# A change to a kernel

A Trainium2 kernel in Tile for eight cores. Each change is traced through the code before it is run; then its result is given, and at the end why.

## The inputs

From the reference program:

~~~python
kernel_name = 'mk_prb_d1_jaxref_r8_ec6bf3'
_drawn_inputs = setup_float32
def setup_float32(seed: int=0):
    np.random.seed(seed)
    _w = jnp.asarray
    def _L0_attn_setup():
        import jax, jax.numpy as jnp
        import numpy as np
        import math
        EMB = 128
        HEADS = 16
        B, S = (2, 256)
        key = jax.random.key(0)
        k_x, k_wq, k_bq, k_wu, k_bu = jax.random.split(key, 5)
        lim = 1.0 / math.sqrt(EMB)
        x = jax.random.normal(k_x, (B, S, EMB), dtype=jnp.float32)
        wq = jax.random.uniform(k_wq, (EMB, EMB), jnp.float32, -lim, lim)
        bq = jax.random.uniform(k_bq, (EMB,), jnp.float32, -lim, lim)
        wu = jax.random.uniform(k_wu, (EMB, EMB), jnp.float32, -lim, lim)
        bu = jax.random.uniform(k_bu, (EMB,), jnp.float32, -lim, lim)
        return {'x': x, 'wq': wq, 'bq': bq, 'wu': wu, 'bu': bu}
    _L0_attn_in = _L0_attn_setup()
    def _L0_ffn_setup():
        import jax, jax.numpy as jnp
        import numpy as np
        D_IN, D_HID = (128, 512)
        def _ternary(key, shape):
            return jax.random.randint(key, shape, -1, 2).astype(jnp.float32)
        def _tlin(x, w, s):
            return jnp.einsum('bsi,oi->bso', x, w) * s
        key = jax.random.key(0)
        ks = jax.random.split(key, 12)
        inv = lambda fan: 1.0 / np.sqrt(fan).astype(np.float32)
        return {'x': jax.random.normal(ks[0], (4, 256, D_IN), dtype=jnp.float32), 'w1_w': _ternary(ks[1], (D_HID, D_IN)), 'w1_s': jax.random.uniform(ks[2], (D_HID,), dtype=jnp.float32) * inv(D_IN), 'w2_w': _ternary(ks[3], (D_HID, D_IN)), 'w2_s': jax.random.uniform(ks[4], (D_HID,), dtype=jnp.float32) * inv(D_IN), 'h1_w': _ternary(ks[5], (D_HID, D_HID)), 'h1_s': jax.random.uniform(ks[6], (D_HID,), dtype=jnp.float32) * inv(D_HID), 'h2_w': _ternary(ks[7], (D_HID, D_HID)), 'h2_s': jax.random.uniform(ks[8], (D_HID,), dtype=jnp.float32) * inv(D_HID), 'w3_w': _ternary(ks[9], (D_IN, D_HID)), 'w3_s': jax.random.uniform(ks[10], (D_IN,), dtype=jnp.float32) * inv(D_HID)}
    _L0_ffn_in = _L0_ffn_setup()
    _d = {'L0_attn_x': _L0_attn_in['x'], 'L0_attn_wq': _L0_attn_in['wq'], 'L0_attn_bq': _L0_attn_in['bq'], 'L0_attn_wu': _L0_attn_in['wu'], 'L0_attn_bu': _L0_attn_in['bu'], 'L0_ffn_w1_w': _L0_ffn_in['w1_w'], 'L0_ffn_w1_s': _L0_ffn_in['w1_s'], 'L0_ffn_w2_w': _L0_ffn_in['w2_w'], 'L0_ffn_w2_s': _L0_ffn_in['w2_s'], 'L0_ffn_h1_w': _L0_ffn_in['h1_w'], 'L0_ffn_h1_s': _L0_ffn_in['h1_s'], 'L0_ffn_h2_w': _L0_ffn_in['h2_w'], 'L0_ffn_h2_s': _L0_ffn_in['h2_s'], 'L0_ffn_w3_w': _L0_ffn_in['w3_w'], 'L0_ffn_w3_s': _L0_ffn_in['w3_s']}
    _x0 = _d['L0_attn_x']
    _d['L0_attn_x'] = jax.random.normal(jax.random.fold_in(jax.random.key(0), 1), (32, 256, 128), dtype=_x0.dtype)
    del _x0
    return _d
def setup_float32(seed=0):
    import zlib
    import numpy as np
    out = dict(_drawn_inputs(seed))
    spreads = {}
    factors = {}
    for name, (base, spread) in spreads.items():
        noise = np.random.default_rng([zlib.crc32(name.encode()), seed]).standard_normal(out[name].shape)
        drawn = base * np.exp(spread * noise) if base else spread * noise
        out[name] = jnp.asarray(drawn.astype(out[name].dtype))
    for name, factor in factors.items():
        out[name] = (out[name] * factor).astype(out[name].dtype)
    return out
def setup_inputs():
    return {k: jnp.asarray(v).astype(jnp.bfloat16) for k, v in setup_float32(0).items()}
~~~

## The kernel

This version passes the check below.

~~~python
from contextlib import ExitStack
from concourse import mybir
from concourse.masks import make_identity
from concourse.replica_groups import get_cc_xor_peer_info
F32 = mybir.dt.float32
BF = mybir.dt.bfloat16
AF = mybir.ActivationFunctionType
OP = mybir.AluOpType
AX = mybir.AxisListType
ET = mybir.EngineType
def input_shard_spec():
    return {"L0_attn_x": (("core_a", "core_b", "hbm"), None, None)}
def kernel(tc, ins, outs):
    with ExitStack() as st:
        _body(tc, ins, outs, st)
def _body(tc, ins, outs, st):
    nc = tc.nc
    out = outs[0]
    x_d = ins["L0_attn_x"]
    sb = st.enter_context(tc.sbuf_pool(name="sb", bufs=1))
    pp = st.enter_context(tc.sbuf_pool(name="pp", bufs=3))
    early = st.enter_context(ExitStack())
    psS = early.enter_context(tc.psum_pool(name="psS", bufs=3))
    psM = early.enter_context(tc.psum_pool(name="psM", bufs=2))
    st.enter_context(tc.manual_schedule(engines={ET.PE, ET.Activation, ET.DVE, ET.SP, ET.Pool}))
    def sbt(name, shape, dt=BF):
        return sb.tile(shape, dt, name=name)
    def big():
        return psS.tile([128, 2, 512], F32, name="S")
    def bank():
        return psM.tile([128, 512], F32, name="M")
    cur = [None, 2]
    evac = []
    def flush():
        for f in evac:
            f()
        evac.clear()
        cur[1] = 2
    def slot():
        if cur[1] == 2:
            flush()
            cur[:] = bank(), 1
            return cur[0][:, 0:256]
        cur[1] = 2
        return cur[0][:, 256:512]
    def full():
        flush()
        return bank()
    xs = sbt("xs", [128, 4, 2, 128])
    xv = x_d.rearrange("b (p a) e -> p b a e", a=2)
    nc.sync.dma_start(out=xs[:, 0:2], in_=xv[:, 0:2])
    nc.scalar.dma_start(out=xs[:, 2:4], in_=xv[:, 2:4])
    zz = sbt("zz", [128, 512])
    nc.vector.memset(zz[:], 0.0)
    bq4 = sbt("bq4", [128, 16])
    nc.vector.memset(bq4[:], 0.0)
    eps = sbt("eps", [128, 1], F32)
    nc.vector.memset(eps[:], 1e-5)
    scr = sbt("scr", [128, 2], F32)
    nc.scalar.activation(out=scr[:, 0:1], in_=eps[:], func=AF.Sqrt)
    wqz = sbt("wqz", [128, 16, 32])
    nc.vector.memset(wqz[:], 0.0)
    wqn = sbt("wqn", [128, 128])
    nc.scalar.dma_start(out=wqn[:], in_=ins["L0_attn_wq"][:, :])
    def tload(name, kc, n):
        t = sbt(name + "_t", [128, kc, n])
        for ci in range(kc):
            nc.sync.dma_start_transpose(out=t[:, ci, :], in_=ins[name][:, 128 * ci:128 * ci + 128])
        return t
    def bload(name, n):
        t = sbt(name + "_b", [128, n])
        nc.sync.dma_start(out=t[:], in_=ins[name].rearrange("(o e) -> o e", o=1).to_broadcast([128, n]))
        return t
    w1b = bload("L0_ffn_w1_s", 512)
    w1r = tload("L0_ffn_w1_w", 1, 512)
    w2b = bload("L0_ffn_w2_s", 512)
    w2r = tload("L0_ffn_w2_w", 1, 512)
    h1b = bload("L0_ffn_h1_s", 512)
    h1r = tload("L0_ffn_h1_w", 4, 512)
    bub = bload("L0_attn_bu", 128)
    wun = sbt("wun", [128, 128])
    nc.sync.dma_start(out=wun[:], in_=ins["L0_attn_wu"][:, :])
    h2b = bload("L0_ffn_h2_s", 512)
    h2r = tload("L0_ffn_h2_w", 4, 512)
    s3b = bload("L0_ffn_w3_s", 128)
    w3r = tload("L0_ffn_w3_w", 4, 128)
    ident = sbt("ident", [128, 128])
    make_identity(nc, ident[:])
    I32 = sbt("I32", [128, 4, 8])
    nc.gpsimd.tensor_copy(I32[:], ident[:].rearrange("p (x q) -> p x q", x=4)[:, :, 0:8])
    bqT = ins["L0_attn_bq"].rearrange("(j d) -> d j", d=8)
    for r in range(4):
        nc.gpsimd.dma_start(out=bq4[32 * r:32 * r + 8, :], in_=bqT)
    w1T = sbt("w1T", [128, 1, 512])
    w2T = sbt("w2T", [128, 1, 512])
    h1T = sbt("h1T", [128, 4, 512])
    h2T = sbt("h2T", [128, 4, 512])
    w3T = sbt("w3T", [128, 4, 128])
    def wscale(o, i, b, ci):
        nc.gpsimd.tensor_tensor(out=o[:, ci], in0=i[:, ci], in1=b[:], op=OP.mult)
    wt = big()
    def warm(n):
        for _ in range(n):
            nc.tensor.matmul(wt[:, 0, :], lhsT=zz[:, 0:128], rhs=zz[:], start=True, stop=True, skip_group_check=True)
    st6 = sbt("st6", [128, 8, 6], F32)
    mv = sbt("mv", [128, 8, 2], F32)
    sd = sbt("sd", [128, 8], F32)
    rstd = sbt("rstd", [128, 8], F32)
    xn = sbt("xn", [128, 8, 128])
    xT = sbt("xT", [128, 1024])
    def stats(i):
        nc.vector.bn_stats(out=st6[:, i, :], in_=xs[:, i // 2, i % 2, :])
    def aggr(hf):
        for i in range(4 * hf, 4 * hf + 4):
            nc.vector.bn_aggr(out=mv[:, i, :], in_=st6[:, i, :])
    def rs(hf):
        s4 = slice(4 * hf, 4 * hf + 4)
        nc.vector.reciprocal(out=rstd[:, s4], in_=sd[:, s4])
    def sq(hf):
        s4 = slice(4 * hf, 4 * hf + 4)
        nc.scalar.activation(out=sd[:, s4], in_=mv[:, s4, 1], func=AF.Sqrt, bias=eps[:, 0:1])
    def nrm_v(i):
        nc.vector.tensor_scalar(out=xn[:, i, :], in0=xs[:, i // 2, i % 2, :], scalar1=mv[:, i, 0:1],
                                scalar2=rstd[:, i:i + 1], op0=OP.subtract, op1=OP.mult)
    def nrm_p(i):
        nc.gpsimd.tensor_scalar(out=xn[:, i, :], in0=xs[:, i // 2, i % 2, :], scalar1=mv[:, i, 0:1],
                                scalar2=rstd[:, i:i + 1], op0=OP.subtract, op1=OP.mult)
    def tr_mm(tv, srcs):
        for q, sr in enumerate(srcs):
            nc.tensor.transpose(tv[:, q * 128:q * 128 + 128], sr, ident[:])
    def bf(ap):
        return ap.bitcast(BF)
    wqt = bf(wt[:, 1, :])[:, 0:128]
    xc = bf(bank()[:])
    Vsb = sbt("Vsb", [128, 16, 2, 4, 9])
    wur = sbt("wur", [128, 2, 4, 2, 2, 8])
    resid = sbt("resid", [128, 8, 128], F32)
    res2 = sbt("res2", [128, 8, 128], F32)
    ones = sbt("ones", [128, 1])
    On = sbt("On", [128, 16, 4, 2, 2, 8])
    nc.gpsimd.memset(Vsb[:, :, :, :, 8:9], 1.0)
    nc.gpsimd.memset(ones[:], 1.0)
    warm(7)
    tr_mm(wqt, [wqn[:]])
    for i in range(4):
        stats(i)
    aggr(0)
    sq(0)
    nc.scalar.copy(wqz[:, :, 0:8], wqt.rearrange("p (j d) -> p j d", d=8))
    for i in range(4, 8):
        stats(i)
    rs(0)
    aggr(1)
    sq(1)
    nc.scalar.activation(out=scr[:, 1:2], in_=eps[:], func=AF.Exp)
    wscale(w1T, w1r, w1b, 0)
    for i in range(4):
        nrm_v(i)
    rs(1)
    nrm_p(7)
    nrm_v(4)
    warm(3)
    tr_mm(xc[:, 0:512], [xn[:, i, :] for i in range(4)])
    nc.vector.tensor_copy(xT[:, 0:512], xc[:, 0:512])
    nrm_v(5)
    nrm_v(6)
    wscale(w2T, w2r, w2b, 0)
    for ci in range(4):
        wscale(h1T, h1r, h1b, ci)
    nc.gpsimd.memset(On[:, :, :, 1], 0.0)
    def pool_late():
        wv = wun[:].rearrange("e (h b j d) -> e h j b d", h=2, b=4, j=2)
        for h in range(2):
            for jj in range(2):
                nc.gpsimd.tensor_copy(wur[:, jj, :, :, h], wv[:, h, jj].rearrange("e b (o d) -> e b o d", o=1).to_broadcast([128, 4, 2, 8]))
        nc.gpsimd.tensor_tensor(out=resid[:], in0=xs[:].rearrange("p b a e -> p (b a) e"),
                                in1=bub[:].rearrange("p (o e) -> p o e", o=1).to_broadcast([128, 8, 128]), op=OP.add)
    KX = sbt("KX", [128, 16, 16, 16])
    sil = sbt("sil", [128, 4, 1024])
    hT = sbt("hT", [128, 4, 1024])
    def q_mm(pv, y0, j0, n):
        for jj in range(n):
            for r in range(4):
                nc.tensor.matmul(pv[32 * r:32 * r + 32, jj].rearrange("k y (a q) -> k y a q", a=2), lhsT=wqz[:, j0 + jj, :],
                                 rhs=xT[:, 64 * y0:64 * y0 + 256].rearrange("k (a y r q) -> k r y a q", a=2, y=4, r=4)[:, r],
                                 start=True, stop=True, skip_group_check=True)
    def q_ev(pv, y0, ya, ny, j0, n):
        nc.vector.tensor_tensor(out=KX[:, y0 + ya:y0 + ya + ny, j0:j0 + n].rearrange("k y j q -> k j y q"), in0=pv[:, :, ya:ya + ny],
                                in1=bq4[:, j0:j0 + n].rearrange("k (j o q) -> k j o q", o=1, q=1).to_broadcast([128, n, ny, 16]), op=OP.add)
    def q_pair(k, jh):
        pv = full()[:].rearrange("k (j y q) -> k j y q", j=8, y=4)
        q_mm(pv, 4 * k, 8 * jh, 8)
        evac.append(lambda: q_ev(pv, 4 * k, 0, 4, 8 * jh, 8))
    th = [sbt("th%d" % i, [128, 2, 512], F32) for i in range(2)]
    def a_mm(u, ps):
        nc.tensor.matmul(ps, lhsT=w1T[:, 0, 128 * (u % 4):128 * (u % 4) + 128], rhs=xT[:, 512 * (u // 4):512 * (u // 4) + 512],
                         start=True, stop=True, skip_group_check=True)
    def a_act(u, n, ps):
        nc.scalar.activation(out=th[u // 2 % 2][:, u % 2:u % 2 + n], in_=ps, func=AF.Tanh, scale=0.5)
    def a_ev(u, n, ps):
        nc.vector.scalar_tensor_tensor(out=sil[:, u % 4:u % 4 + n, 512 * (u // 4):512 * (u // 4) + 512], in0=th[u // 2 % 2][:, u % 2:u % 2 + n],
                                       scalar=1.0, in1=ps, op0=OP.add, op1=OP.mult)
    def b_pair(k, h):
        cs = slice(256 * k, 256 * k + 256)
        ps = full()
        for i in range(2):
            c = 2 * h + i
            nc.tensor.matmul(ps[:, 256 * i:256 * i + 256], lhsT=w2T[:, 0, 128 * c:128 * c + 128], rhs=xT[:, cs],
                             start=True, stop=True, skip_group_check=True)
        evac.append(lambda: nc.vector.tensor_tensor(out=hT[:, 2 * h:2 * h + 2, cs], in0=ps[:].rearrange("p (c q) -> p c q", c=2),
                                                    in1=sil[:, 2 * h:2 * h + 2, cs], op=OP.mult))
    def v_piece(y4):
        ps = slot()
        for y in range(4):
            for h in range(2):
                o = (2 * y + h) * 32
                nc.tensor.matmul(ps[:, o:o + 32], lhsT=KX[:, y4 + y, 8 * h:8 * h + 8].rearrange("k j q -> k (j q)"),
                                 rhs=I32[:].rearrange("p x i -> p (x i)"), start=True, stop=True, skip_group_check=True)
        def ev():
            nc.vector.tensor_copy(Vsb[:, y4:y4 + 4, :, :, 0:8].rearrange("p y h x i -> p (y h x) i"),
                                  ps.rearrange("p (k i) -> p k i", i=8))
        evac.append(ev)
    SC = 1.0 / (128.0 ** 0.5)
    OT = sbt("OT", [128, 4, 16, 4, 8])
    rec = sbt("rec", [128, 16, 8], F32)
    okm = sbt("okm", [128, 16, 8])
    pre = sbt("pre", [128, 4, 1024])
    g1 = sbt("g1", [128, 4, 1024])
    g2 = sbt("g2", [128, 4, 1024])
    Ps = {}
    nxt = [None]
    def idle(n, w=512):
        if nxt[0] is None:
            nxt[0] = big()
        for _ in range(n):
            nc.tensor.matmul(nxt[0][:, 0, 0:w], lhsT=zz[:, 0:128], rhs=zz[:, 0:w], start=True, stop=True, skip_group_check=True)
    def fill(y):
        Ss = [nxt[0] if nxt[0] is not None else big(), big()]
        nxt[0] = None
        for h in range(2):
            for r in range(4):
                nc.tensor.matmul(Ss[r // 2][:, r % 2, 256 * h:256 * h + 256],
                                 lhsT=KX[32 * r:32 * r + 32, y, 8 * h:8 * h + 8].rearrange("k j q -> k (j q)"),
                                 rhs=KX[32 * r:32 * r + 32, y].rearrange("k j q -> k (j q)"), start=True, stop=True, skip_group_check=True)
        P = pp.tile([128, 4, 2, 256], BF, name="P")
        Ps[y] = (P, Ss)
    def expo(y, rp):
        P, Ss = Ps[y]
        nc.scalar.activation(out=P[:, 2 * rp:2 * rp + 2].rearrange("p r h q -> p (r h q)"), in_=Ss[rp][:].rearrange("p r q -> p (r q)"),
                             func=AF.Exp, scale=SC)
    Oe = sbt("Oe", [128, 16, 72], F32)
    def av_mm(po, P, y):
        pov = po.rearrange("p (k i) -> p k i", i=9)
        for r in range(4):
            for hq in range(2):
                for h in range(2):
                    nc.tensor.matmul(pov[:, 2 * r + hq, :], lhsT=P[:, r, h, 128 * hq:128 * hq + 128],
                                     rhs=Vsb[:, y, h, r, :], start=h == 0, stop=h == 1, skip_group_check=True)
    def av(y):
        P, _ = Ps[y]
        ps = slot()
        av_mm(ps[:, 0:72], P, y)
        evac.append(lambda: nc.vector.tensor_copy(Oe[:, y, :], ps[:, 0:72]))
    def norm_a(y0, n, eng):
        pk = Oe[:, y0:y0 + n].rearrange("p y (s h i) -> p (y s) h i", s=4, h=2)
        rk = rec[:, y0:y0 + n].rearrange("p y (s h) -> p (y s) h", s=4)
        nc.vector.reciprocal(out=rk, in_=pk[:, :, :, 8])
        nc.vector.tensor_scalar(out=okm[:, y0:y0 + n].rearrange("p y (s h) -> p (y s) h", s=4), in0=pk[:, :, :, 8],
                                scalar1=1e30, scalar2=None, op0=OP.is_le)
        eng.tensor_tensor(out=On[:, y0:y0 + n, :, 0].rearrange("p y s h d -> p (y s) h d"), in0=pk[:, :, :, 0:8],
                          in1=rk.rearrange("p s (h o) -> p s h o", o=1).to_broadcast([128, 4 * n, 2, 8]), op=OP.mult)
    def norm_b(y0, n):
        nc.vector.transpose(out=OT[:, :, y0:y0 + n].rearrange("p k y r q -> p (y r) k q"),
                            in_=On[:, y0:y0 + n].rearrange("p y r z h d -> p (y r) (z h d)"))
    def h1_mm(ps, k, co):
        cs = slice(256 * k, 256 * k + 256)
        for ci in range(4):
            nc.tensor.matmul(ps, lhsT=h1T[:, ci, 128 * co:128 * co + 128], rhs=hT[:, ci, cs], start=ci == 0, stop=ci == 3, skip_group_check=True)
    def h1_piece(k, co):
        ps = slot()
        h1_mm(ps, k, co)
        evac.append(lambda: nc.vector.tensor_copy(pre[:, co, 256 * k:256 * k + 256], ps))
    def h1_pair(k, h):
        ps = full()
        for i in range(2):
            h1_mm(ps[:, 256 * i:256 * i + 256], k, 2 * h + i)
        evac.append(lambda: nc.vector.tensor_copy(pre[:, 2 * h:2 * h + 2, 256 * k:256 * k + 256], ps[:].rearrange("p (c q) -> p c q", c=2)))
    wuT = sbt("wuT", [128, 2, 128])
    def wu_tr():
        ps = slot()
        for k in range(2):
            nc.tensor.matmul(ps[:, k * 128:k * 128 + 128], lhsT=wur[:, k].rearrange("e b z h d -> e (b z h d)"), rhs=ident[:],
                             start=True, stop=True, skip_group_check=True)
        evac.append(lambda: nc.vector.tensor_copy(wuT[:], ps.rearrange("p (k e) -> p k e", k=2)))
    def wu_mm(k, ps):
        for a in range(2):
            for jj in range(2):
                nc.tensor.matmul(ps[:, 128 * a:128 * a + 128], lhsT=OT[:, 2 * jj + a, 4 * k:4 * k + 4].rearrange("p y r q -> p (y r q)"),
                                 rhs=wuT[:, jj, :], start=jj == 0, stop=jj == 1, skip_group_check=True)
        return lambda: nc.vector.tensor_tensor(out=res2[:, 2 * k:2 * k + 2], in0=ps.rearrange("p (a e) -> p a e", a=2),
                                               in1=resid[:, 2 * k:2 * k + 2], op=OP.add)
    def wu_piece(k):
        evac.append(wu_mm(k, slot()))
    aps = [bank()[:], bank()[:]]
    for u in range(2):
        a_mm(u, aps[u])
        a_act(u, 1, aps[u].rearrange("p (o q) -> p o q", o=1))
    tq = big()
    q0 = tq[:].rearrange("k t (j y q) -> k (t j) y q", j=8, y=4)
    q_mm(q0, 0, 0, 16)
    q_ev(q0, 0, 0, 2, 0, 16)
    ab = big()
    for u in (2, 3):
        a_mm(u, ab[:, u - 2, :])
    a_act(2, 2, ab[:])
    xb = bf(wt[:, 1, :])
    tr_mm(xb[:, 512:1024], [xn[:, i, :] for i in range(4, 8)])
    nc.vector.tensor_copy(xT[:, 512:1024], xb[:, 512:1024])
    q_ev(q0, 0, 2, 2, 0, 16)
    a_ev(2, 2, ab[:])
    for u in range(2):
        a_ev(u, 1, aps[u].rearrange("p (o q) -> p o q", o=1))
    fill(0)
    L = lambda f, *a: (lambda: f(*a))
    H = [L(h1_piece, n // 4, n % 4) for n in range(16)]
    HH = [L(h1_pair, n // 2, n % 2) for n in range(8)]
    BB = [L(b_pair, n // 2, n % 2) for n in range(8)]
    QQ = [L(q_pair, n // 2, n % 2) for n in range(8)]
    V = [L(v_piece, 4 * k) for k in range(4)]
    W = [L(wu_piece, k) for k in range(4)]
    jobs = [[V[0], BB[0]],
            [QQ[2], BB[1]],
            [H[0], QQ[3]],
            [H[1], BB[2]],
            [V[1], H[2], BB[3]],
            [H[3], QQ[4]],
            [H[4], QQ[5]],
            [H[5], BB[4]],
            [V[2], H[6], BB[5]],
            [H[7], QQ[6]],
            [H[8], QQ[7]],
            [H[9], BB[6]],
            [V[3], H[10], BB[7]],
            [H[11], wu_tr],
            [H[12], W[0], W[1]],
            [H[13], W[2]]]
    X = {3: 4, 5: 6}
    JD = [1, 1, 0, 0, 0, 0, 0, 0, 0, 0, 0, 0, 0, 0, 1, 1]
    for y in range(16):
        expo(y, 0)
        expo(y, 1)
        if y in X:
            pa = big()
            for i in range(2):
                a_mm(X[y] + i, pa[:, i, :])
            a_act(X[y], 2, pa[:])
        if y + 1 < 16:
            idle(JD[y])
            fill(y + 1)
        if y:
            av(y - 1)
        for j in jobs[y]:
            j()
        flush()
        if y in X:
            a_ev(X[y], 2, pa[:])
        if y and y % 4 == 0:
            norm_a(y - 4, 4, nc.gpsimd)
            pool_late() if y == 4 else None
        elif 4 < y < 11:
            i = (0, 1, 2, None, 3, 4)[y - 5]
            if i is not None and i < 4:
                wscale(h2T, h2r, h2b, i)
            elif i == 4:
                for ci in range(4):
                    wscale(w3T, w3r, s3b, ci)
        if y > 4 and y % 4 == 2:
            norm_b(y - 6, 4)
    av(15)
    H[14]()
    H[15]()
    flush()
    norm_a(12, 4, nc.vector)
    norm_b(12, 4)
    early.close()
    psH = st.enter_context(tc.psum_pool(name="psH", bufs=3, reuse_waits="tile"))
    psY = st.enter_context(tc.psum_pool(name="psY", bufs=5, reuse_waits="tile"))
    def ybank():
        return psY.tile([128, 512], F32, name="Y")
    def cols(t, u):
        if u < 6:
            return t[:, :, 128 * u:128 * u + 128]
        return t[:, :, 768:1024].rearrange("p c (a q) -> p c a q", a=2)[:, :, :, 64 * (u - 6):64 * (u - 6) + 64]
    def gelu1(c0, n):
        nc.scalar.activation(out=g1[:, :, c0:c0 + n], in_=pre[:, :, c0:c0 + n], func=AF.Gelu, scale=0.5)
    for c0, n in ((0, 128), (128, 128), (256, 256), (512, 256), (768, 256)):
        gelu1(c0, n)
    Hs = {}
    Ys = {}
    def h2_mm(u):
        H = Hs[u] = psH.tile([128, 512], F32, name="H")
        rhs = cols(g1, u)
        for co in range(4):
            for ci in range(4):
                o = H[:, 128 * co:128 * co + 128]
                nc.tensor.matmul(o if u < 6 else o.rearrange("p (a q) -> p a q", a=2), lhsT=h2T[:, ci, 128 * co:128 * co + 128], rhs=rhs[:, ci],
                                 start=ci == 0, stop=ci == 3, skip_group_check=True)
        iv = H[:].rearrange("p (c q) -> p c q", c=4) if u < 6 else H[:].rearrange("p (c a q) -> p c a q", c=4, a=2)
        nc.scalar.activation(out=cols(g2, u), in_=iv, func=AF.Gelu)
    def fin(k):
        Y = ybank()
        if k < 3:
            Ys[k] = Y[:, 0:256].rearrange("p (a e) -> p a e", a=2)
            lts = [cols(g2, 2 * k + a) for a in range(2)]
        else:
            q = 64 * (k - 3)
            Ys[k] = Y[q:q + 64, 0:256].rearrange("p (a e) -> p a e", a=2)
            lts = [cols(g2, k + 3)[:, :, a] for a in range(2)]
        for a in range(2):
            for ci in range(4):
                nc.tensor.matmul(Ys[k][:, a], lhsT=lts[a][:, ci], rhs=w3T[:, ci, :], start=ci == 0, stop=ci == 3, skip_group_check=True)
    sok = sbt("sok", [1, 1], F32)
    bad = sbt("bad", [1, 1], mybir.dt.int32)
    h2_mm(0)
    h2_mm(1)
    h2_mm(2)
    okp = ybank()
    nc.tensor.matmul(okp[0:1, 0:128], lhsT=ones[:], rhs=okm[:].rearrange("p y k -> p (y k)"), start=True, stop=True, skip_group_check=True)
    nc.vector.tensor_reduce(out=sok[:], in_=okp[0:1, 0:128], axis=AX.X, op=OP.min)
    nc.vector.tensor_scalar(out=bad[:], in0=sok[:], scalar1=127.5, scalar2=None, op0=OP.is_lt)
    wu_mm(3, ybank()[:, 0:256])()
    h2_mm(3)
    fin(0)
    h2_mm(4)
    h2_mm(5)
    fin(1)
    h2_mm(6)
    fin(2)
    h2_mm(7)
    fin(3)
    fin(4)
    mrow = sbt("mrow", [128, 4, 2], F32)
    PF = sbt("PF", [128, 4, 2, 256])
    PT = sbt("PT", [128, 4, 2, 256])
    def exact():
        Z = [Hs[5], Hs[6], Hs[7]]
        for y in range(16):
            for r in range(4):
                S = Z[r % 3][:].rearrange("p (h q) -> p h q", h=2)
                m = mrow[:, r]
                for h in range(2):
                    nc.tensor.matmul(S[:, h], lhsT=KX[32 * r:32 * r + 32, y, 8 * h:8 * h + 8].rearrange("k j q -> k (j q)"),
                                     rhs=KX[32 * r:32 * r + 32, y].rearrange("k j q -> k (j q)"), start=True, stop=True, skip_group_check=True)
                nc.vector.tensor_reduce(out=m, in_=S, axis=AX.X, op=OP.max)
                nc.vector.tensor_scalar(out=m, in0=m, scalar1=-SC, scalar2=None, op0=OP.mult)
                for h in range(2):
                    nc.scalar.activation(out=PF[:, r, h], in_=S[:, h], func=AF.Exp, scale=SC, bias=m[:, h:h + 1])
            for t in range(2):
                tv = bf(Z[t][:])
                for r in range(2):
                    for hk in range(2):
                        for hq in range(2):
                            o = 512 * r + 256 * hk + 128 * hq
                            nc.tensor.transpose(tv[:, o:o + 128], PF[:, 2 * t + r, hq, 128 * hk:128 * hk + 128], ident[:])
                nc.vector.tensor_copy(PT[:, 2 * t:2 * t + 2].rearrange("p r h q -> p (r h q)"), tv)
            av_mm(Z[2][:, 0:72], PT, y)
            nc.vector.tensor_copy(Oe[:, y, :], Z[2][:, 0:72])
        norm_a(0, 16, nc.vector)
        norm_b(0, 16)
        for k in range(4):
            wu_mm(k, Z[k % 2][:, 0:256])()
    evs = [sbt("ev%d" % k, [128, 8, 256]) for k in range(4)]
    for e in evs:
        nc.gpsimd.memset(e[:, 1:8], 0.0)
    parts = [(0, 0, 128), (1, 0, 128), (2, 0, 128), (3, 0, 64), (3, 64, 64)]
    evk = [evs[b][q:q + n] for b, q, n in parts]
    ov = out.rearrange("(R b) (p a) e -> p R b (a e)", R=8, a=2)
    with tc.collective(replica_groups=[list(range(8))], shared_outs=[e[:] for e in evs], sems=5) as cc:
        cc.wait_entry_barrier(synchronizes=[e[:] for e in evs])
        unsafe = nc.values_load(bad[0:1, 0:1], min_val=0, max_val=1)
        with tc.If(unsafe > 0):
            exact()
        for k, (b, q, n) in enumerate(parts):
            nc.vector.tensor_tensor(out=evk[k][:, 0, :].rearrange("p (a e) -> p a e", a=2), in0=Ys[k], in1=res2[q:q + n, 2 * b:2 * b + 2], op=OP.add)
        for arm in tc.SwitchCoreId([ET.Pool, ET.SP], n=128):
            r = arm.logical % 8
            for k, (b, q, n) in enumerate(parts):
                if r == 0:
                    peers = [get_cc_xor_peer_info(arm.logical ^ i, i) for i in range(1, 8)]
                    cc.wait_inc(cc.sems[k], sum(bin(p.peer_dma_mask).count("1") for p in peers), acquire=[evk[k]])
                    nc.sync.dma_start(out=ov[q:q + n, :, b, :], in_=evk[k])
                else:
                    p = get_cc_xor_peer_info(arm.logical, r)
                    cc.remote_dma(evk[k][:, r, :], evk[k][:, 0, :], remote_sem=cc.sems[k], pid=p.peer_pid,
                                  routing_id=p.peer_routing_id, dma_engine_mask=p.peer_dma_mask)
~~~

## The check

Each version is built for the chip and then run in the instruction-level simulator with its race detector on. The run must end, and the outputs must be finite and agree with the reference within bounds. A version can fail by a data race, a semaphore race, a deadlock, NaN or inf, wrong values, a read of memory that it has not written, or a refusal by the build. The simulator fills memory that was never written with NaN and refuses most reads of bytes that still belong to an earlier tile. Tile gives a tile its slot at its first write; tiles of one tag take their slots in the order in which the code first writes them, while other ready work may be reordered; a deadlock over slots is found when the kernel is built.

## Change 1, to the kernel above

~~~diff
--- before.py
+++ after.py
@@ -191,15 +191,18 @@
         pv = full()[:].rearrange("k (j y q) -> k j y q", j=8, y=4)
         q_mm(pv, 4 * k, 8 * jh, 8)
         evac.append(lambda: q_ev(pv, 4 * k, 0, 4, 8 * jh, 8))
-    th = [sbt("th%d" % i, [128, 2, 512], F32) for i in range(2)]
     def a_mm(u, ps):
         nc.tensor.matmul(ps, lhsT=w1T[:, 0, 128 * (u % 4):128 * (u % 4) + 128], rhs=xT[:, 512 * (u // 4):512 * (u // 4) + 512],
                          start=True, stop=True, skip_group_check=True)
+    ths = {}
     def a_act(u, n, ps):
-        nc.scalar.activation(out=th[u // 2 % 2][:, u % 2:u % 2 + n], in_=ps, func=AF.Tanh, scale=0.5)
+        t = ths[u] = sbt("th%d" % u, [128, n, 512], F32)
+        nc.scalar.activation(out=t[:], in_=ps, func=AF.Tanh, scale=0.5)
     def a_ev(u, n, ps):
-        nc.vector.scalar_tensor_tensor(out=sil[:, u % 4:u % 4 + n, 512 * (u // 4):512 * (u // 4) + 512], in0=th[u // 2 % 2][:, u % 2:u % 2 + n],
-                                       scalar=1.0, in1=ps, op0=OP.add, op1=OP.mult)
+        for lo, m in ((u, min(n, 4 - u % 4)), (u + 4 - u % 4, n - (4 - u % 4))):
+            if m > 0:
+                nc.vector.scalar_tensor_tensor(out=sil[:, lo % 4:lo % 4 + m, 512 * (lo // 4):512 * (lo // 4) + 512], in0=ths[u][:, lo - u:lo - u + m],
+                                               scalar=1.0, in1=ps[:, lo - u:lo - u + m], op0=OP.add, op1=OP.mult)
     def b_pair(k, h):
         cs = slice(256 * k, 256 * k + 256)
         ps = full()
@@ -234,14 +237,17 @@
             nxt[0] = big()
         for _ in range(n):
             nc.tensor.matmul(nxt[0][:, 0, 0:w], lhsT=zz[:, 0:128], rhs=zz[:, 0:w], start=True, stop=True, skip_group_check=True)
-    def fill(y):
+    def fill(y, mid=None):
         Ss = [nxt[0] if nxt[0] is not None else big(), big()]
         nxt[0] = None
-        for h in range(2):
-            for r in range(4):
-                nc.tensor.matmul(Ss[r // 2][:, r % 2, 256 * h:256 * h + 256],
-                                 lhsT=KX[32 * r:32 * r + 32, y, 8 * h:8 * h + 8].rearrange("k j q -> k (j q)"),
-                                 rhs=KX[32 * r:32 * r + 32, y].rearrange("k j q -> k (j q)"), start=True, stop=True, skip_group_check=True)
+        for rp in range(2):
+            for h in range(2):
+                for r in (2 * rp, 2 * rp + 1):
+                    nc.tensor.matmul(Ss[rp][:, r % 2, 256 * h:256 * h + 256],
+                                     lhsT=KX[32 * r:32 * r + 32, y, 8 * h:8 * h + 8].rearrange("k j q -> k (j q)"),
+                                     rhs=KX[32 * r:32 * r + 32, y].rearrange("k j q -> k (j q)"), start=True, stop=True, skip_group_check=True)
+            if rp == 0 and mid:
+                mid()
         P = pp.tile([128, 4, 2, 256], BF, name="P")
         Ps[y] = (P, Ss)
     def expo(y, rp):
@@ -301,25 +307,22 @@
                                                in1=resid[:, 2 * k:2 * k + 2], op=OP.add)
     def wu_piece(k):
         evac.append(wu_mm(k, slot()))
-    aps = [bank()[:], bank()[:]]
-    for u in range(2):
-        a_mm(u, aps[u])
-        a_act(u, 1, aps[u].rearrange("p (o q) -> p o q", o=1))
+    a0 = bank()[:].rearrange("p (o q) -> p o q", o=1)
+    a_mm(0, a0[:, 0])
+    a_act(0, 1, a0)
     tq = big()
     q0 = tq[:].rearrange("k t (j y q) -> k (t j) y q", j=8, y=4)
     q_mm(q0, 0, 0, 16)
     q_ev(q0, 0, 0, 2, 0, 16)
-    ab = big()
-    for u in (2, 3):
-        a_mm(u, ab[:, u - 2, :])
-    a_act(2, 2, ab[:])
-    xb = bf(wt[:, 1, :])
-    tr_mm(xb[:, 512:1024], [xn[:, i, :] for i in range(4, 8)])
-    nc.vector.tensor_copy(xT[:, 512:1024], xb[:, 512:1024])
+    tr_mm(xc[:, 512:1024], [xn[:, i, :] for i in range(4, 8)])
+    a12 = big()
+    for u in (1, 2):
+        a_mm(u, a12[:, u - 1, :])
+    a_act(1, 2, a12[:])
     q_ev(q0, 0, 2, 2, 0, 16)
-    a_ev(2, 2, ab[:])
-    for u in range(2):
-        a_ev(u, 1, aps[u].rearrange("p (o q) -> p o q", o=1))
+    nc.vector.tensor_copy(xT[:, 512:1024], xc[:, 512:1024])
+    a_ev(1, 2, a12[:])
+    a_ev(0, 1, a0)
     fill(0)
     L = lambda f, *a: (lambda: f(*a))
     H = [L(h1_piece, n // 4, n % 4) for n in range(16)]
@@ -328,42 +331,45 @@
     QQ = [L(q_pair, n // 2, n % 2) for n in range(8)]
     V = [L(v_piece, 4 * k) for k in range(4)]
     W = [L(wu_piece, k) for k in range(4)]
-    jobs = [[V[0], BB[0]],
-            [QQ[2], BB[1]],
-            [H[0], QQ[3]],
-            [H[1], BB[2]],
-            [V[1], H[2], BB[3]],
-            [H[3], QQ[4]],
-            [H[4], QQ[5]],
-            [H[5], BB[4]],
-            [V[2], H[6], BB[5]],
-            [H[7], QQ[6]],
-            [H[8], QQ[7]],
-            [H[9], BB[6]],
-            [V[3], H[10], BB[7]],
-            [H[11], wu_tr],
-            [H[12], W[0], W[1]],
-            [H[13], W[2]]]
-    X = {3: 4, 5: 6}
-    JD = [1, 1, 0, 0, 0, 0, 0, 0, 0, 0, 0, 0, 0, 0, 1, 1]
+    jobs = [[BB[0]],
+            [QQ[2], BB[2]],
+            [QQ[3], BB[1]],
+            [H[0], BB[3]],
+            [V[1], H[1]],
+            [H[2], QQ[4]],
+            [H[3], QQ[5]],
+            [H[4], BB[4]],
+            [V[2], H[5], BB[5]],
+            [H[6], QQ[6]],
+            [H[7], QQ[7]],
+            [H[8], BB[6]],
+            [V[3], H[9], BB[7]],
+            [H[10], wu_tr],
+            [H[11], W[0], W[1]],
+            [H[12], W[2]]]
+    X = {0: (3, 2), 3: (5, 2), 5: (7, 1)}
+    JD = [2, 1, 1, 1, 0, 0, 0, 0, 0, 0, 0, 0, 0, 0, 1, 1]
     for y in range(16):
         expo(y, 0)
         expo(y, 1)
+        pa = None
         if y in X:
-            pa = big()
-            for i in range(2):
-                a_mm(X[y] + i, pa[:, i, :])
-            a_act(X[y], 2, pa[:])
+            u, n = X[y]
+            pa = big()[:, 0:n]
+            a_act(u, n, pa)
+        if y == 0:
+            V[0]()
+            flush()
         if y + 1 < 16:
             idle(JD[y])
-            fill(y + 1)
+            fill(y + 1, (lambda: [a_mm(u + i, pa[:, i]) for i in range(n)]) if y in X else None)
         if y:
             av(y - 1)
         for j in jobs[y]:
             j()
         flush()
         if y in X:
-            a_ev(X[y], 2, pa[:])
+            a_ev(u, n, pa)
         if y and y % 4 == 0:
             norm_a(y - 4, 4, nc.gpsimd)
             pool_late() if y == 4 else None
@@ -377,6 +383,7 @@
         if y > 4 and y % 4 == 2:
             norm_b(y - 6, 4)
     av(15)
+    H[13]()
     H[14]()
     H[15]()
     flush()
~~~

### Trace

1. Hunks in order.
- Hunk 1: the two shared `th` tiles give way to one `sb` tile per `a_act` call (`th0`, `th1`, `th3`, `th5`, `th7`, fp32, `[128, n, 512]`); `a_ev` splits its range at a multiple of 4.
- Hunk 2: `fill` issues its score matmuls by `rp`, with a callback `mid` between the two halves; touches tag `S` of `psS` (bufs=3, two banks each).
- Hunk 3: prologue. One `M` tile `a0` instead of two; the second transpose goes to `xc[:, 512:1024]` instead of `wt`; `a12` in tag `S`; the `xT` copy moves later.
- Hunk 4: new `jobs`, `X`, `JD`; `a_act(u, n, pa)` stays before `fill`, while the `a_mm` calls move into `mid`; `V[0]` moves ahead.
- Hunk 5: `H[13]()` is added after the loop.

2. Hunk 1, indices of `a_ev`.
- u=0, n=1: first pair (0, 1); second m = 1−4 < 0, skipped.
- u=1, n=2: (1, 2); second m = −1.
- u=3, n=2: (3, 1) and (4, 1), writing `sil[:, 3, 0:512]` and `sil[:, 0, 512:1024]`, with `lo - u` = 0 and 1.
- u=5, n=2: (5, 2). u=7, n=1: (7, 1); second m = 0.
- All eight chunks 0..7 are covered once. The names `th%d` differ, so each has its own tag.
- Space: old 2 × 4 KiB = 8 KiB; new 2+4+4+4+2 = 16 KiB per partition. The large tiles (`evs` 16, `th` 16, `P` 12, `KX`, `sil`, `hT`, `pre`, `g1`, `g2` 48, raw and scaled weights 22, `resid`/`res2` 8, `PF`/`PT` 8, the rest near 30) come to about 160 KiB, well inside 208 KiB.
- Operands: `in0` in SBUF, `in1` in PSUM, one PSUM input on VectorE, legal.

3. Hunk 3, tag `M` (bufs=2). `xc` holds slot 0 and `a0` slot 1; both live until the `xT[:, 512:1024]` copy and `a_ev(0, 1, a0)`. The next `M` tile is `V[0]`'s `slot()`, traced after both readers, so no third tile is needed early. `a_mm(1)` and `a_mm(2)` read `xT[:, 0:512]` since `u // 4` = 0, written by the first copy. The transpose into bf16 columns 512..1023 of `xc` shares a bank with the first copy's read; it is one tile, and Tile orders same-bank pairs of two engines within a tile. Here `a_mm(0, ...)` precedes `a_act(0, 1, a0)` and both `a_mm` precede `a_act(1, 2, a12[:])`: written, then read.

4. Hunk 3, tag `S`. `wt` slot A, `tq` slot B, `a12` slot C. `wt` now ends at the last of `warm(3)` and the `wqz` copy. `fill(0)` takes two tiles: A (after `wt`) and B (after the second `q_ev`). All releasing readers are traced before `fill(0)`, so the prologue holds no cycle.

5. Hunk 4, trip y=0, as traced:
- `expo(0, 0)`, `expo(0, 1)` read `Ss` of `fill(0)`.
- `u, n = 3, 2`; `pa = big()[:, 0:n]`; then `a_act(u, n, pa)`, that is `nc.scalar.activation(out=t[:], in_=ps, func=AF.Tanh, scale=0.5)` with `ps = pa`.
- `V[0]()`, `flush()`, `idle(2)`: `nxt[0] = big()`, two zero matmuls.
- `fill(1, mid)`: four matmuls into `Ss[0]`, then `mid()` runs `a_mm(3, pa[:, 0])` and `a_mm(4, pa[:, 1])`.
Question: who writes `pa` before the Tanh reads it? In the old code `a_mm(X[y] + i, pa[:, i, :])` stood between `big()` and `a_act`. The diff removes those lines; the only writers of `pa` are now inside the lambda, and the lambda runs in `fill`, several statements after `a_act`. Dependencies follow trace order, so the activation is the first access of a fresh tile and it is a read. The later matmuls come after it as writes over a read, not as its producers. No printed line writes `pa` earlier.

6. What the read meets. A tile gets its slot at its first write, and at the Tanh `pa` has had none. Whichever `S` slot it ends in held `a12` or a score tile of `fill(0)`, all fully written, so the bytes belong to an earlier tile; the simulator refuses such a read. How the builder treats a read of a tile with no slot is not printed. The same pattern repeats at y=3 (`X[3] = (5, 2)`) and y=5 (`X[5] = (7, 1)`). Were the read let through, `th3` would hold the tanh of stale data and `sil` chunks 3..7 would be wrong.

7. Slot cycle on `S` at y=0? Tiles: `pa`, `nxt[0]` (`Ss[0]` of fill 1), `Ss[1]`. The three earlier holders are released by `a_ev(1, 2)`, `expo(0, 0)` and `expo(0, 1)`, all traced before. Three new tiles fit three slots. `pa` is released by `a_ev(3, 2, pa)` at the end of the trip. At y=1, `idle(1)` and `fill(2)` need two slots, from `pa` and from `expo(1, 0)`. At y=5, `JD[5]` = 0 and `fill(6)` takes two tiles beside `pa`, again three. With matmul writes alone the count closes; the slot order is disturbed only by the early read of step 5.

8. Jobs against their inputs.
- y=0: `BB[0]` = (k=0, h=0) reads `sil` chunks 0, 1 at columns 0..255, written in the prologue.
- y=1: `BB[2]` = (1, 0) needs chunks 0, 1 at 256..511. y=2: `BB[1]` needs chunks 2, 3; chunk 3 comes from `a_ev` at y=0.
- `H[0]` at y=3 reads `hT[:, 0:4, 0:256]` from `BB[0]` and `BB[1]`, flushed at y=0 and y=2.
- `H[4]` (k=1) at y=7 needs `BB[2]`, `BB[3]` (y=1, 3). `H[8]` at y=11 needs `BB[4]`, `BB[5]` (y=7, 8), which read u=4..7, done by y=5. `H[12]` at y=15 needs `BB[6]`, `BB[7]` (y=11, 12).
- `QQ[2]`, `QQ[3]` flush at y=1, 2, before `fill(4)` at y=3. `V[0]` flushes before `av(0)` at y=1.
- `a_mm(4)` reads `xT[:, 512:1024]`, copied in the prologue.
Every producer is traced ahead of its consumer.

9. Hunks 2 and 5. In `fill`, row tiles r=0..3 still go to separate banks (`Ss[rp][:, r % 2]`), and the two `h` writes of one bank come from the same row tile. After the loop: `av(15)` and `H[13]` share one `M` bank, `H[14]` flushes and opens the next with `H[15]`; `H[0]`..`H[15]` each run once.

10. Weighing. One fault stands on every schedule: the Tanh at y=0 reads `pa` before its only writers. It comes first in the loop, ahead of any wrong value or NaN in the output. A refusal or slot deadlock at build over a read with no prior write is possible but not shown by the printed lines. The forecast is a refused read of PSUM not written under that tile.

Verdict before the run: it reads memory that it has not written, or goes out of bounds (chance of passing: 3 in 100).

### Result

The version failed with a data race.

~~~text
concourse.bass_interp.WorkerRaceCondition: Worker process crashed during simulation: 1 (exit code 1), 2 (exit code 1), 3 (exit code 1), 4 (exit code 1), 5 (exit code 1), 6 (exit code 1), 7 (exit code 1), 8 (exit code 1)
Worker 1 raised bass_rust.PsumBankConflict: PSUM bank conflict (core 0): Activation READ(S_348) and the earlier DVE READ(S_326) both use PSUM bank 2, partitions 0-31, and nothing orders them: the earlier instruction is DVE instruction #34 and engine Activation is only synchronized with DVE instructions through #32. Two engines may not access one 2048-byte PSUM bank within the same 32-partition quadrant at the same time, reads included and whether or not their bytes overlap (here partitions 0-127 on DVE and 0-127 on Activation): the bank is one single-ported RAM per partition and the hardware d [cut]
Prior Instruction I-333 : DVE TensorScalarPtr wait:S[Activation_88]>=7 out=[dt.bfloat16@sil_242_set+1024:[[4096, 128], [1024, 2], [1, 512]]] in=[dt.float32@th1_329_set:[[1024, 128], [1, 1024]], 1, dt.float32@S_326_set:[[1024, 128], [1, 1024]]] op0=AluOpType.add reverse0=False op1=AluOpType.mult reverse1=False apply_transpose=False is_tensor_scalar_addr=False is_scalar_tensor_tensor=True is_tensor_tensor_scan=False negate_second_output=False  update:S[DVE_88]++1 layer=timed_kernel
Current Instruction I-350 : ACT Activation out=[dt.float32@th3_349_set:[[1024, 128], [1, 1024]]] in=[dt.float32@S_348_set:[[1024, 128], [1, 1024]], 0, 0.5, 0] func=ActivationFunctionType.Tanh  update:S[Activation_88]+=2 layer=timed_kernel
Prior Instruction Traceback:
File "kernel.py", line 15, in kernel
_body(tc, ins, outs, st)
~~~

## Trying a fix

Step 5 found it. I-350 is its Tanh, writing `th3` from S_348, the unwritten `pa`. Without a matmul first, nothing orders it after I-333, `a_ev(1, 2, a12[:])` reading S_326 (DVE #34), on bank 2. The message is cut. Each `a_act` must follow its `a_mm` calls, at every `X` trip.

~~~diff
--- before.py
+++ after.py
@@ -357,5 +357,4 @@
             u, n = X[y]
             pa = big()[:, 0:n]
-            a_act(u, n, pa)
         if y == 0:
             V[0]()
@@ -363,5 +362,5 @@
         if y + 1 < 16:
             idle(JD[y])
-            fill(y + 1, (lambda: [a_mm(u + i, pa[:, i]) for i in range(n)]) if y in X else None)
+            fill(y + 1, (lambda: [a_mm(u + i, pa[:, i]) for i in range(n)] + [a_act(u, n, pa)]) if y in X else None)
         if y:
             av(y - 1)
~~~

The matmuls become the first writes of `pa`, so they wait for the slot's old readers, and Tanh waits for the matmuls. At y=0, tag `S` is first written as `nxt[0]`, `pa`, `Ss[1]`; `a_ev(1, 2)`, `expo(0, 0)` and `expo(0, 1)` free three slots without waiting for these writes. y=3 and y=5 count alike. Remaining risk: `pa` is created before, but written after, `Ss[0]`, or a fault hidden in the new jobs. Passing is likely. Chance of passing: 86 in 100.

The patched version passed the check.

The pass confirms that with `a_act(u, n, pa)` traced behind the `a_mm` calls in `mid`, all three `X` trips run clean and the counts on tag `S` hold; it was not run on a chip. The patch cures the fault and adds only the missing order of write before read. It keeps the split of `fill`, the new `jobs` and the one-tile-per-call `th`; on ScalarE the Tanh still follows the same two `expo` calls. No hunk was tested alone.

## Why change 1 failed

The deciding rule agrees with the Trainium skill, "PSUM — Partial Sum Buffer": two engines may not touch one bank and quadrant together, reads included. Tile gives a slot at the first write, so only a write of `pa` takes the wait for the slot's earlier holder. In the original kernel `a_mm` stood between `big()` and `a_act`, and that write protected the Tanh. A chip would be harmed: the Tanh would read stale PSUM, and an overlap raises `PSUM_COLLISION` by that page (not run on a chip).

The trace in hindsight. Step 5 found the faulty line. Step 6 chose the wrong symptom: "the bytes belong to an earlier tile; the simulator refuses such a read." It asked who wrote the bytes and never asked whether the slot's earlier holder was still being read on another engine. Step 4 had placed `a12` in slot C and the two tiles of `fill(0)` in A and B, so `pa` could follow `a12`, whose last reader `a_ev(1, 2, a12[:])` runs on VectorE with `in1=ps`. Between `a_act(1, 2, a12[:])` and the Tanh, ScalarE runs only the two `expo` calls, which wait on matmuls.

Step 7 holds as a count of slots against a deadlock, and it named `a_ev(1, 2)` as a releasing reader, but it did not go on to note that only a write of `pa` waits for that release. Step 10 repeated the forecast of a refused read and did not weigh a race. The stale read that the trace forecast comes from the same fault, and in the patched version the Tanh reads what the two or one `a_mm` calls wrote.

To carry over. When a change leaves a read as the first access of a fresh PSUM pool tile, find the slot's previous holder and the engines that access it. If one of them is another engine than the new read's, no write of the new tile stands between them and no other wait orders the two, a bank conflict can be reported before the stale read. The read of an unwritten tile is a fault either way.
